# A change to a kernel

A Trainium2 kernel in raw Bass. Each change is traced through the code before it is run; then its result is given, and at the end why.

## The inputs

The reference program's inputs, by name, type and shape:

~~~text
x: float32 [8, 512, 512]
condB_theta: float32 [8]
condB_phi: float32 [8]
itok_B_34_63: int32 [8]
fside_Bx16xSxS_0: float32 [8, 16, 512, 512]
itok_B_0_15: int32 [8]
condB_dt: float32 [8]
mask_Bx1xSxS_bk0: bool [8, 1, 512, 512]
L1_cond_W_ada: float32 [512, 1024]
L1_cond_b_ada: float32 [1024]
L1_cond_Wq: float32 [512, 512]
L1_cond_bq: float32 [512]
L1_cond_Wk: float32 [512, 512]
L1_cond_bk: float32 [512]
L1_cond_Wv: float32 [512, 512]
L1_cond_bv: float32 [512]
L1_cond_Wo: float32 [512, 512]
L1_cond_bo: float32 [512]
L1_cond_W1: float32 [512, 2048]
L1_cond_b1: float32 [2048]
L1_cond_W2: float32 [2048, 512]
L1_cond_b2: float32 [512]
L1_cond_g2: float32 [512]
L1_cond_beta2: float32 [512]
L2_cond_down_W: float32 [128, 512]
L2_cond_down_b: float32 [128]
L2_cond_up_W: float32 [512, 128]
L2_cond_up_b: float32 [512]
L2_cond_expert_W: float32 [16, 128, 128]
L2_cond_expert_b: float32 [16, 128]
L2_cond_domain_emb: float32 [16, 128]
L2_cond_ln_gamma: float32 [512]
L2_cond_ln_beta: float32 [512]
L3_cond_A_grid: float32 [2, 512, 512]
L3_cond_B_grid: float32 [3, 512, 512]
~~~

## The kernel

This version passes the check below. Parts that the changes do not touch are left out, as marked.

~~~python
import math
from contextlib import ExitStack
import concourse.bass as bass
import concourse.mybir as mybir
# ... lines 5 to 10 stand in the diff
S = 512
D = 512
T = S // P
DT = D // P
HEADS = 16
DH = D // HEADS
GH = P // DH
GROUPS = HEADS // GH
STEPS = GROUPS * T
UNITS = STEPS * GH
FF = 2048
FT = FF // P
ADP = 128
EXPERTS = 16
MASKED = -1.0e30
EPS = 1e-5
HALF = D // 2
COND = 2 * D + 4
START = 1
# ... lines 30 to 34 left out
def apart(engine, passed):
    engine.sem_inc(passed, 1)
def identity(nc, pool, ident, zeroed):
    nc.gpsimd.memset(ident[:, :], 0.0).then_inc(zeroed, 1)
# ... lines 39 to 41 left out
def setup(nc, a, cond_dram, bias_dram):
    B = a["x"].shape[0]
    with ExitStack() as ctx:
        def sb(name, shape, dt=F32):
            return ctx.enter_context(nc.sbuf_tensor("su_" + name, shape, dt))
        def sem(name):
            return ctx.enter_context(nc.semaphore("su_" + name))
        ident = sb("ident", [P, P])
        w_ada = sb("w_ada", [P, DT, 2 * D])
        wo = sb("wo", [P, DT, D])
        bv = sb("bv", [P, DT])
        bo = sb("bo", [P, D])
# ... lines 54 to 62 left out
        cond = sb("cond", [B, COND])
        bias = sb("bias", [P, D])
# ... lines 65 to 67 left out
        small_in, wada_in, wo_in = sem("small_in"), sem("wada_in"), sem("wo_in")
        zeroed, ident_made, chain, waved = sem("zeroed"), sem("ident_made"), sem("chain"), sem("waved")
        turned, turned_out, cond_mm, bias_mm = sem("turned"), sem("turned_out"), sem("cond_mm"), sem("bias_mm")
        rows_done, stored = sem("rows_done"), sem("stored")
        SMALL = 7
        with nc.Block() as block:
            @block.sync
            def _(sp):
                sp.dma_start(step_i[:, :], a["itok_B_34_63"].rearrange("(b o) -> b o", o=1)).then_inc(small_in, 16)
                sp.dma_start(freqs[:, :], a["freqs"].partition_broadcast(B)).then_inc(small_in, 16)
# ... lines 78 to 80 left out
                sp.dma_start(b_ada[:, :], a["L1_cond_b_ada"].partition_broadcast(B)).then_inc(small_in, 16)
                sp.dma_start(w_ada[:, :, :], a["L1_cond_W_ada"].rearrange("(t p) n -> p t n", p=P)).then_inc(wada_in, 16)
                sp.dma_start(wo[:, :, :], a["L1_cond_Wo"].rearrange("(t p) n -> p t n", p=P)).then_inc(wo_in, 16)
                sp.dma_start(bv[:, :], a["L1_cond_bv"].rearrange("(t p) -> p t", p=P), allow_slow_non_contiguous=True).then_inc(wo_in, 16)
                sp.dma_start(bo[:, :], a["L1_cond_bo"].partition_broadcast(P)).then_inc(wo_in, 16)
                sp.wait_ge(rows_done, 2)
                sp.dma_start(cond_dram, cond[:, :]).then_inc(stored, 16)
                sp.dma_start(bias_dram, bias[:, :]).then_inc(stored, 16)
                sp.wait_ge(stored, 32)
            @block.gpsimd
            def _(pool):
                identity(nc, pool, ident, zeroed).then_inc(ident_made, 1)
            @block.vector
            def _(dve):
# ... lines 95 to 114 left out
                v.tensor_copy(silu_t[:, :, :].rearrange("p t b -> p (t b)"), ps_t[:, 0:DT * B]).then_inc(turned_out, 1)
                dve.wait_ge(cond_mm, 1)
                v.tensor_tensor(cond[:, 0:2 * D].rearrange("b (c n) -> b c n", c=2), ps_c[0:B, :, :],
                                b_ada[:, :].rearrange("b (c n) -> b c n", c=2), ALU.add).then_inc(chain, 1)
                dve.wait_ge(chain, done[0] + 1)
                v.tensor_scalar(cond[:, 0:D], cond[:, 0:D], 1.0, None, ALU.add).then_inc(chain, 1)
# ... lines 121 to 123 left out
                v.tensor_tensor(bias[:, :], ps_b[:, :], bo[:, :], ALU.add).then_inc(rows_done, 1)
                done_chain = done[0]
            @block.scalar
            def _(act):
# ... lines 128 to 133 left out
            def _(pe):
                pe.wait_ge(ident_made, 1)
                pe.wait_ge(waved, 2)
                for t in range(DT):
                    last = nc.tensor.transpose(ps_t[:, t * B:(t + 1) * B], silu[:, t * P:(t + 1) * P], ident[0:B, 0:B])
# ... lines 139 to 141 left out
                for c in range(2):
                    for t in range(DT):
                        last = nc.tensor.matmul(ps_c[0:B, c, :], silu_t[:, t, :], w_ada[:, t, c * D:(c + 1) * D],
                                                start=(t == 0), stop=(t == DT - 1))
                last.then_inc(cond_mm, 1)
                pe.wait_ge(wo_in, 48)
                for t in range(DT):
                    last = nc.tensor.matmul(ps_b[:, :], bv[:, t:t + 1].to_broadcast([P, P]), wo[:, t, :],
                                            start=(t == 0), stop=(t == DT - 1))
                last.then_inc(bias_mm, 1)
def attention(nc, a, cond_dram, bias_dram, x1_dram):
    B = a["x"].shape[0]
    with ExitStack() as ctx:
        def sb(name, shape, dt=F32):
            return ctx.enter_context(nc.sbuf_tensor("at_" + name, shape, dt))
        def sem(name):
            return ctx.enter_context(nc.semaphore("at_" + name))
# ... lines 159 to 165 stand in the diff
        x_in = sb("x_in", [P, T, D])
        cond = sb("cond", [P, COND])
        rot_a, rot_b = sb("rot_a", [P, D]), sb("rot_b", [P, D])
# ... lines 169 to 185 stand in the diff
        spoilt = [sb(f"spoilt{i}", [P, GH]) for i in range(2)]
        recip = [sb(f"recip{i}", [P, GH]) for i in range(2)]
        recip_b = [sb(f"recip_b{i}", [P, P]) for i in range(2)]
        ctx_t = sb("ctx_t", [P, GROUPS, S])
        ps_s = [bank(f"ps_s{i}") for i in range(2)]
        ps_p = [bank(f"ps_p{i}") for i in range(2)]
        ps_x = [bank(f"ps_x{i}") for i in range(2)]
        ps_m = [bank(f"ps_m{i}") for i in range(2)]
        weights_in, zeroed, ident_made, consts = sem("weights_in"), sem("zeroed"), sem("ident_made"), sem("consts")
        x_landed, cond_landed, mask_landed = sem("x_landed"), sem("cond_landed"), sem("mask_landed")
        bias_landed = [sem(f"bias_landed{i}") for i in range(RING)]
# ... lines 197 to 202 stand in the diff
        probs_turned = sem("probs_turned")
        turned_taken = [sem(f"turned_taken{i}") for i in range(2)]
        recip_made, recip_ready, recip_spread, recip_copied = sem("recip_made"), sem("recip_ready"), sem("recip_spread"), sem("recip_copied")
        spoil_chain = sem("spoil_chain")
# ... lines 207 to 252 stand in the diff
                    g_.tensor_tensor(rstd[:, :], moments[:, :, 1], eps[:, :], ALU.add).then_inc(mod_chain, 1)
                    pool.wait_ge(mod_chain, START + 4 * n + 1)
                    g_.tensor_tensor(rstd[:, :], rstd[:, :], power[:, :], ALU.pow).then_inc(rstd_made, 1)
                def modulate(n):
                    pool.wait_ge(norm_chain, START + NORM * n + NORM)
                    pool.wait_ge(rstd_made, n + 1)
                    scale = cond[:, 0:D].unsqueeze(1).to_broadcast([P, T, D])
                    shift = cond[:, D:2 * D].unsqueeze(1).to_broadcast([P, T, D])
                    g_.tensor_tensor(xn[:, :, :], xn[:, :, :], scale, ALU.mult).then_inc(mod_chain, 1)
                    pool.wait_ge(mod_chain, START + 4 * n + 2)
# ... lines 263 to 291 stand in the diff
                def link(ins):
                    ins.then_inc(norm_chain, 1)
                    k[0] += 1
                def ready():
                    dve.wait_ge(norm_chain, START + NORM * n + k[0])
                x4 = x_in[:, :, :].rearrange("p t (f c) -> p (t f) c", c=4)
                y4 = xn[:, :, :].rearrange("p t (f c) -> p (t f) c", c=4)
                sin, cos = cond[:, 2 * D:2 * D + 2], cond[:, 2 * D + 2:2 * D + 4]
                for c in range(2):
                    first, second = x4[:, :, 2 * c], x4[:, :, 2 * c + 1]
                    ready()
                    if c == 0:
                        dve.wait_ge(x_landed, 16 * n + 16)
                        dve.wait_ge(cond_landed, 16 * n + 16)
                    link(v.tensor_scalar(rot_a[:, :], second, sin[:, c:c + 1], None, ALU.mult))
                    yield
                    link(v.tensor_scalar(rot_b[:, :], first, sin[:, c:c + 1], None, ALU.mult))
                    yield
                    ready()
                    link(v.scalar_tensor_tensor(y4[:, :, 2 * c], first, cos[:, c:c + 1], rot_a[:, :], ALU.mult, ALU.add))
                    yield
                    link(v.scalar_tensor_tensor(y4[:, :, 2 * c + 1], second, cos[:, c:c + 1], rot_b[:, :], ALU.mult, ALU.subtract))
                    yield
                ready()
                for t in range(T):
                    link(v.bn_stats(stats[:, t, :], xn[:, t, :]))
                    yield
                ready()
                apart(dve, passed)
                for t in range(T):
                    link(v.bn_aggr(moments[:, t, :], stats[:, t, :]))
                yield
                yield
                yield
                yield
                dve.wait_ge(rstd_made, n + 1)
                ready()
                for t in range(T):
                    link(v.tensor_scalar(xn[:, t, :], xn[:, t, :], moments[:, t, 0:1], rstd[:, t:t + 1],
                                         ALU.subtract, ALU.mult))
                    yield
# ... lines 333 to 364 stand in the diff
                                  ps_p[u % 2][:, :]).then_inc(turned_taken[u % 2], 1)
                def reciprocal(b, s):
                    dve.wait_ge(probs_ready, UNITS * b + GH * (s + 1))
                    i = s % 2
                    n = 3 * (STEPS * b + s)
                    v.tensor_scalar(spoilt[i][:, :], neg_max[i][:, :], 1.0e10, None, ALU.mult).then_inc(recip_made, 1)
                    v.reciprocal(recip[i][:, :], sums[i][:, :]).then_inc(recip_made, 1)
                    dve.wait_ge(recip_made, n + 2)
                    v.scalar_tensor_tensor(spoilt[i][:, :], neg_max[i][:, :], 1.0e10, spoilt[i][:, :],
                                           ALU.mult, ALU.subtract).then_inc(recip_made, 1)
                    dve.wait_ge(recip_made, n + 3)
                    v.tensor_tensor(recip[i][:, :], recip[i][:, :], spoilt[i][:, :], ALU.add).then_inc(recip_ready, 1)
                def take_ctx(b, s):
                    g, t = s // T, s % T
                    dve.wait_ge(recip_copied, STEPS * b + s + 1)
                    v.tensor_tensor(ctx_t[:, g, t * P:(t + 1) * P], ps_x[s % 2][:, 0:P], recip_b[s % 2][:, :],
                                    ALU.mult).then_inc(ctx_taken, 1)
                def make_mask(n):
                    dve.wait_ge(mask_landed, 16 * n + 16)
# ... lines 384 to 396 stand in the diff
                            take_turned(b, t - 3)
# ... lines 398 to 434 stand in the diff
                                   ps_p[u % 2][:, :]).then_inc(turned_taken[u % 2], 1)
                def copy_recip(b, s):
# ... lines 437 to 457 stand in the diff
                        act.wait_ge(job_taken[i], START + NJ * b + NJ)
                    act.dma_start(x1_dram[b].rearrange("(p t) d -> p t d", t=T), residual[:, :, :]).then_inc(x1_stored, 16)
            @block.tensor
            def _(pe):
                def job(b, n, products):
                    i = n % 2
                    pe.wait_ge(job_taken[i], START + NJ * b + n // 2)
# ... lines 465 to 484 stand in the diff
                    pe.wait_ge(probs_ready, UNITS * b + u + 1)
# ... lines 486 to 492 stand in the diff
                    for i in range(2):
                        pe.wait_ge(turned_taken[i], START + (UNITS // 2) * b + 2 * s + 2)
                    pe.wait_ge(ctx_taken, STEPS * b + s + 1)
                    for t in range(T):
                        for h in range(GH):
                            col = g * P + h * DH
                            last = nc.tensor.matmul(ps_x[s % 2][h * DH:(h + 1) * DH, 0:P], v_sb[:, t, col:col + DH],
                                                    probs_t[s % 2][:, h, t, :], start=(t == 0), stop=(t == T - 1))
                    last.then_inc(ctx_ready, 1)
                    pe.wait_ge(recip_ready, STEPS * b + s + 1)
                    for h in range(GH):
                        last = nc.tensor.matmul(ps_x[s % 2][h * DH:(h + 1) * DH, P:2 * P],
                                                recip[s % 2][:, h:h + 1].to_broadcast([P, DH]), ident[:, :],
# ... lines 506 to 513 stand in the diff
                    for t in range(DT):
                        i = t % 2
                        pe.wait_ge(job_taken[i], START + NJ * b + t // 2)
                        for j in range(T):
                            last = nc.tensor.transpose(ps_m[i][:, j * P:(j + 1) * P], xn[:, j, t * P:(t + 1) * P], ident[:, :])
# ... lines 519 to 540 stand in the diff
        def sb(name, shape, dt=F32):
            return ctx.enter_context(nc.sbuf_tensor("ff_" + name, shape, dt))
        def sem(name):
            return ctx.enter_context(nc.semaphore("ff_" + name))
        def bank(name):
            return ctx.enter_context(nc.psum_tensor("ff_" + name, [P, 512], F32))
        ident = sb("ident", [P, P])
        w1, w2 = sb("w1", [P, DT, FF]), sb("w2", [P, FT, D])
        b1 = sb("b1", [P, FT])
        b2, g2, beta2 = sb("b2", [P, D]), sb("g2", [P, DT]), sb("beta2", [P, DT])
        down, down_t, down_b = sb("down", [P, D]), sb("down_t", [P, DT, ADP]), sb("down_b", [P, 1])
        up, up_t, up_b = sb("up", [P, DT, ADP]), sb("up_t", [P, D]), sb("up_b", [P, D])
# ... lines 553 to 563 left out
        power, eps = sb("power", [P, T]), sb("eps", [P, T])
# ... lines 565 to 575 left out
        weights_in, zeroed, ident_made = sem("weights_in"), sem("zeroed"), sem("ident_made")
        pick_chain, picked, consts = sem("pick_chain"), sem("picked"), sem("consts")
        setup_mm, setup_taken = sem("setup_mm"), sem("setup_taken")
        x1_landed, norm_chain, rstd_made, hidden_ready = sem("x1_landed"), sem("norm_chain"), sem("rstd_made"), sem("hidden_ready")
        filled = [sem(f"filled{i}") for i in range(4)]
        taken = [sem(f"taken{i}") for i in range(4)]
        x1_base, expert_chain = sem("x1_base"), sem("expert_chain")
        x2_base, y_chain, rstd_y_made, y_ready, y_stored = sem("x2_base"), sem("y_chain"), sem("rstd_y_made"), sem("y_ready"), sem("y_stored")
        passed = sem("passed")
        eps_chain, gamma_done = sem("eps_chain"), sem("gamma_done")
        JOB_H, JOB_1, JOB_2, JOB_X = 0, DT, DT + FT, DT + FT + T
        JOB_DOWN = JOB_X + DT
        JOB_MIX, JOB_UP = JOB_DOWN + 1, JOB_DOWN + 2
        JOBS = JOB_UP + T
        JOBS += -JOBS % 4
        NJ = JOBS // 4
        EMPTY = range(JOB_UP + T, JOBS)
        NORM = 3 * T
        Y_NORM = 3 * T
        WEIGHTS = 16
        with nc.Block() as block:
            @block.sync
            def _(sp):
                for counted in [*taken, y_stored, x2_base]:
                    sp.sem_inc(counted, START)
                def load(out, array, **how):
                    sp.dma_start(out, array, **how).then_inc(weights_in, 16)
# ... lines 603 to 617 left out
                sp.dma_start(gamma[:, :], a["L2_cond_ln_gamma"].partition_broadcast(P)).then_inc(consts, 16)
                sp.dma_start(beta[:, :], a["L2_cond_ln_beta"].partition_broadcast(P)).then_inc(consts, 16)
# ... lines 620 to 627 left out
                sp.wait_ge(y_stored, START + 16 * B)
                sp.wait_ge(x1_landed, 16 * B + 16)
            @block.gpsimd
            def _(pool):
                g_ = nc.gpsimd
                identity(nc, pool, ident, zeroed).then_inc(ident_made, 1)
                g_.memset(eps[:, :], EPS).then_inc(ident_made, 1)
                pool.wait_ge(ident_made, 2)
                g_.memset(power[:, :], -0.5).then_inc(eps_chain, 1)
                def inverse_deviation(n, out, source, ready, chain_before, made):
                    pool.wait_ge(ready, chain_before)
                    pool.wait_ge(eps_chain, n)
                    g_.tensor_tensor(out[:, :], source[:, :, 1], eps[:, :], ALU.add).then_inc(eps_chain, 1)
                    pool.wait_ge(eps_chain, n + 1)
                    g_.tensor_tensor(out[:, :], out[:, :], power[:, :], ALU.pow).then_inc(made, 1)
                def base_of_x2(b):
                    pool.wait_ge(norm_chain, NORM * b + NORM)
                    pool.wait_ge(x2_base, START + b)
                    pool.wait_ge(taken[(JOB_UP + T - 1) % 4], START + NJ * b)
                    g_.tensor_tensor(x2[:, :, :], x1[:, :, :], b2[:, :].unsqueeze(1).to_broadcast([P, T, D]),
                                     ALU.add).then_inc(x1_base, 1)
                pool.wait_ge(weights_in, 16 * WEIGHTS)
                inverse_deviation(1, rstd, moments, norm_chain, 2 * T, rstd_made)
                with pool.Fori(0, B) as b:
                    base_of_x2(b)
                    inverse_deviation(2 * b + 2, rstd, moments, norm_chain, NORM * b + NORM + 2 * T, rstd_made)
                    pool.wait_ge(filled[(JOB_X + DT - 1) % 4], NJ * b + (JOB_X + DT - 1) // 4 + 1)
                    g_.tensor_tensor(x2[:, :, :], x2[:, :, :], up_b[:, :].unsqueeze(1).to_broadcast([P, T, D]),
                                     ALU.add).then_inc(x2_base, 1)
                    inverse_deviation(2 * b + 3, rstd_y, moments_y, y_chain, Y_NORM * b + 2 * T, rstd_y_made)
                    pool.wait_ge(y_chain, Y_NORM * b + Y_NORM)
                    pool.wait_ge(consts, 32)
                    g_.tensor_tensor(y[:, :, :], y[:, :, :], gamma[:, :].unsqueeze(1).to_broadcast([P, T, D]),
                                     ALU.mult).then_inc(gamma_done, 1)
                    pool.wait_ge(gamma_done, b + 1)
                    g_.tensor_tensor(y[:, :, :], y[:, :, :], beta[:, :].unsqueeze(1).to_broadcast([P, T, D]),
                                     ALU.add).then_inc(y_ready, 1)
# ... lines 665 to 671 left out
            def normalise(dve, v, out, source, moments, rstd, chain):
                for t in range(T):
                    v.tensor_scalar(out[:, t, :], source[:, t, :], moments[:, t, 0:1], rstd[:, t:t + 1],
                                    ALU.subtract, ALU.mult).then_inc(chain, 1)
            @block.vector
            def _(dve):
# ... lines 678 to 683 left out
                dve.wait_ge(weights_in, 16 * WEIGHTS)
                dve.wait_ge(ident_made, 1)
# ... lines 686 to 705 left out
                dve.wait_ge(rstd_made, 1)
                normalise(dve, v, hidden, x1, moments, rstd, norm_chain)
                with dve.Fori(0, B) as b:
                    def take(job):
                        dve.wait_ge(filled[job % 4], NJ * b + job // 4 + 1)
# ... lines 711 to 749 left out
            def _(act):
                act.wait_ge(weights_in, 16 * WEIGHTS)
                with act.Fori(0, B) as b:
# ... lines 753 to 755 left out
                    for t in range(0, DT, 2):
                        nc.scalar.activation(ht[:, t, :], take(JOB_H + t), ACT.Identity, scale=g2[:, t:t + 1],
                                             bias=beta2[:, t:t + 1]).then_inc(taken[(JOB_H + t) % 4], 1)
                    for t in range(FT):
                        nc.scalar.activation(act_t[:, t, :], take(JOB_1 + t), ACT.Gelu_apprx_sigmoid,
                                             bias=b1[:, t:t + 1]).then_inc(taken[(JOB_1 + t) % 4], 1)
                    for t in range(0, DT, 2):
                        nc.scalar.copy(x2t[:, t, :], take(JOB_X + t)).then_inc(taken[(JOB_X + t) % 4], 1)
                    nc.scalar.activation(low[:, :], take(JOB_DOWN), ACT.Gelu,
                                         bias=down_b[:, 0:1]).then_inc(taken[JOB_DOWN % 4], 1)
            @block.tensor
            def _(pe):
# ... lines 768 to 821 left out
def stencil(nc, a, y_dram, edge_dram, ghost_dram, out_dram):
    B = a["x"].shape[0]
    W = D + 2
    with ExitStack() as ctx:
        def sb(name, shape, dt=F32):
            return ctx.enter_context(nc.sbuf_tensor("st_" + name, shape, dt))
        def sem(name):
            return ctx.enter_context(nc.semaphore("st_" + name))
        raw = [sb(f"raw{i}", [P, T, D]) for i in range(4)]
# ... lines 831 to 840 left out
        cols = sb("cols", [P, T, 2, W])
# ... lines 842 to 853 left out
        passed = sem("passed")
        LINKS = 24
        with nc.Block() as block:
            @block.sync
            def _(sp):
# ... lines 859 to 892 left out
            def _(pool):
                g_ = nc.gpsimd
# ... lines 895 to 907 left out
            def _(dve):
# ... lines 909 to 994 left out
def program(nc, a, out_dram):
    B = a["x"].shape[0]
    def scratch(name, shape):
        return nc.dram_tensor(name, shape, F32, kind="Internal").ap()
    cond_dram, bias_dram = scratch("cond_rows", [B, COND]), scratch("bias_rows", [P, D])
# ... lines 1000 to 1018 left out
~~~

## The check

Each version is built for the chip and then run in the instruction-level simulator with its race detector on. The run must end, and the outputs must be finite and agree with the reference within bounds. A version can fail by a data race, a semaphore race, a deadlock, NaN or inf, wrong values, a read of memory that it has not written, or a refusal by the build. The simulator fills memory that was never written with NaN and refuses most reads of bytes that still belong to an earlier tile.

## Change 1, to the kernel above

~~~diff
--- before.py
+++ after.py
@@ -5,6 +5,8 @@
 from concourse.alu_op_type import AluOpType as ALU
 ACT = mybir.ActivationFunctionType
 F32 = mybir.dt.float32
+F32R = mybir.dt.float32r
+BF16 = mybir.dt.bfloat16
 I32 = mybir.dt.int32
 U8 = mybir.dt.uint8
 P = 128
@@ -159,7 +161,9 @@
         def bank(name):
             return ctx.enter_context(nc.psum_tensor("at_" + name, [P, 512], F32))
         ident = sb("ident", [P, P])
-        wq, wk, wv, wo = (sb(n, [P, DT, D]) for n in ("wq", "wk", "wv", "wo"))
+        split = [[sb(f"{n}_{part}", [P, DT, D], F32R) for part in ("hi", "lo")] for n in ("wq", "wk", "wv")]
+        wq, wk, wv = split
+        wo = sb("wo", [P, DT, D])
         bq_raw, bq, bk = sb("bq_raw", [P, GROUPS]), sb("bq", [P, GROUPS]), sb("bk", [P, GROUPS])
         bo = sb("bo", [P, D])
         power, eps = sb("power", [P, T]), sb("eps", [P, T])
@@ -169,17 +173,19 @@
         stats = sb("stats", [P, T, 6])
         moments = sb("moments", [P, T, 2])
         rstd = sb("rstd", [P, T])
-        xn = sb("xn", [P, T, D])
+        xn = x_in
         residual = sb("residual", [P, T, D])
         mask_in = sb("mask_in", [P, T, S], U8)
-        masked_add = sb("masked_add", [P, T, S])
-        xt = sb("xt", [P, DT, S])
+        masked_add = sb("masked_add", [P, T, S], BF16)
+        xt = [sb(f"xt_{part}", [P, DT, S], F32R) for part in ("hi", "lo")]
         v_sb = sb("v_sb", [P, T, D])
-        qt = [sb(f"qt{i}", [P, S]) for i in range(2)]
-        kt = [sb(f"kt{i}", [P, S]) for i in range(2)]
-        RING = 4
+        q_parts = [sb(f"q_{part}", [P, S], F32R) for part in ("hi", "lo")]
+        k_parts = [sb(f"k_{part}", [P, S], F32R) for part in ("hi", "lo")]
+        q_stack = [sb(f"q_stack{i}", [P, GH, S], F32R) for i in range(2)]
+        k_stack = [sb(f"k_stack{i}", [P, GH, S], F32R) for i in range(2)]
+        RING = 8
         passed = ctx.enter_context(nc.semaphore("at_passed"))
-        probs = [sb(f"probs{i}", [P, GH, S]) for i in range(RING)]
+        probs = [sb(f"probs{i}", [P, S]) for i in range(RING)]
         probs_t = [sb(f"probs_t{i}", [P, GH, T, P]) for i in range(2)]
         neg_max = [sb(f"neg_max{i}", [P, GH]) for i in range(2)]
         sums = [sb(f"sums{i}", [P, GH]) for i in range(2)]
@@ -197,6 +203,8 @@
         mask_made, bias_masked = sem("mask_made"), sem("bias_masked")
         norm_chain, rstd_made, xn_ready, residual_made = sem("norm_chain"), sem("rstd_made"), sem("xn_ready"), sem("residual_made")
         mod_chain = sem("mod_chain")
+        rounded, weights_split = sem("rounded"), sem("weights_split")
+        stacked = [sem(f"stacked{i}") for i in range(2)]
         job_filled = [sem(f"job_filled{i}") for i in range(2)]
         job_taken = [sem(f"job_taken{i}") for i in range(2)]
         scores_ready, scores_biased, probs_ready = sem("scores_ready"), sem("scores_biased"), sem("probs_ready")
@@ -207,46 +215,66 @@
         ctx_ready, ctx_taken, x1_made, x1_stored = sem("ctx_ready"), sem("ctx_taken"), sem("x1_made"), sem("x1_stored")
         JOBS = 4 + T + 2 * GROUPS + T
         NJ = JOBS // 2
-        JOB_X, JOB_V, JOB_QK, JOB_O = 0, DT, DT + T, DT + T + 2 * GROUPS
+        JOB_X, JOB_QK, JOB_V, JOB_O = 0, DT, DT + 2, DT + T + 2 * GROUPS
+        PARTS = DT + 2 * GROUPS
+        STACKS = 16 * 4 * GH
         NORM = 8 + 3 * T
-        bias_dram_tiles = a["fside_Bx16xSxS_0"].rearrange("b (g h) (p t) k -> b g t p h k", h=GH, t=T)
-        def q_slot(g):
-            return (g - 1) * T * GH + 7
+        bias_dram_tiles = a["fside_Bx16xSxS_0"].rearrange("b h (p t) k -> b h t p k", t=T)
+        def job_q(g):
+            return JOB_QK if g == 0 else JOB_V + T + 2 * (g - 1)
+        def slot_q(g):
+            return (g - 1) * T * GH + 4
+        def slot_o(j):
+            return (STEPS - T + j + 3) * GH
         with nc.Block() as block:
             @block.sync
             def _(sp):
-                for counted in [*job_taken, *turned_taken, x1_stored, mod_chain, norm_chain]:
+                for counted in [*job_taken, *turned_taken, *stacked, x1_stored, mod_chain, norm_chain]:
                     sp.sem_inc(counted, START)
-                for w, n in ((wq, "Wq"), (wk, "Wk"), (wv, "Wv"), (wo, "Wo")):
+                def next_inputs(n):
+                    sp.dma_start(x_in[:, :, :], a["x"][n].rearrange("(p t) d -> p t d", t=T)).then_inc(x_landed, 16)
+                    sp.dma_start(cond[:, :], cond_dram[n].partition_broadcast(P)).then_inc(cond_landed, 16)
+                    sp.dma_start(mask_in[:, :, :], a["mask_Bx1xSxS_bk0"][n, 0].rearrange("(p t) k -> p t k", t=T)).then_inc(mask_landed, 16)
+                def stack(b, g, which):
+                    job = job_q(g) + which
+                    parts, out = ((q_parts, q_stack), (k_parts, k_stack))[which]
+                    sp.wait_ge(job_taken[job % 2], START + NJ * b + job // 2 + 1)
+                    apart(sp, passed)
+                    for h in range(GH):
+                        for row, part in enumerate(((0, 1, 0, 1), (0, 0, 1, 1))[which]):
+                            sp.dma_start(out[g % 2][row * DH:(row + 1) * DH, h, :],
+                                         parts[part][h * DH:(h + 1) * DH, :]).then_inc(stacked[which], 16)
+                next_inputs(0)
+                for w, n in ((residual, "Wq"), (ctx_t, "Wk"), (v_sb, "Wv"), (wo, "Wo")):
                     sp.dma_start(w[:, :, :], a["L1_cond_" + n].rearrange("(t p) n -> p t n", p=P)).then_inc(weights_in, 16)
                 sp.dma_start(bq_raw[:, :], a["L1_cond_bq"].rearrange("(t p) -> p t", p=P), allow_slow_non_contiguous=True).then_inc(weights_in, 16)
                 sp.dma_start(bk[:, :], a["L1_cond_bk"].rearrange("(t p) -> p t", p=P), allow_slow_non_contiguous=True).then_inc(weights_in, 16)
                 sp.dma_start(bo[:, :], bias_dram).then_inc(weights_in, 16)
-                def next_inputs(n):
-                    sp.dma_start(x_in[:, :, :], a["x"][n].rearrange("(p t) d -> p t d", t=T)).then_inc(x_landed, 16)
-                    sp.dma_start(cond[:, :], cond_dram[n].partition_broadcast(P)).then_inc(cond_landed, 16)
-                    sp.dma_start(mask_in[:, :, :], a["mask_Bx1xSxS_bk0"][n, 0].rearrange("(p t) k -> p t k", t=T)).then_inc(mask_landed, 16)
-                next_inputs(0)
                 with sp.Fori(0, B) as b:
                     following = sp.snap((b + 1) % B)
-                    for s in range(STEPS):
-                        if s == 4:
-                            sp.wait_ge(norm_chain, START + NORM * b + NORM)
+                    for u in range(UNITS):
+                        s, h = u // GH, u % GH
+                        for g in range(GROUPS):
+                            if u == (slot_q(g) + 8 if g else RING - 1):
+                                stack(b, g, 0)
+                            if u == (slot_q(g) + 12 if g else RING - 1):
+                                stack(b, g, 1)
+                        if u == 16:
+                            sp.wait_ge(residual_made, b + 1)
                             apart(sp, passed)
-                            sp.wait_ge(xn_ready, b + 1)
                             sp.wait_ge(mask_made, b + 1)
                             apart(sp, passed)
                             next_inputs(following)
-                        sp.wait_ge(probs_turned, UNITS * b + GH * (s + 1))
+                        sp.wait_ge(probs_turned, UNITS * b + u + 1)
                         apart(sp, passed)
-                        sp.dma_start(probs[s % RING][:, :, :], bias_dram_tiles[b, s // T, s % T]).then_inc(bias_landed[s % RING], 16)
+                        sp.dma_start(probs[u % RING][:, :], bias_dram_tiles[b, (s // T) * GH + h, s % T]).then_inc(bias_landed[u % RING], 16)
                 sp.wait_ge(x1_stored, START + 16 * B)
             @block.gpsimd
             def _(pool):
                 g_ = nc.gpsimd
                 identity(nc, pool, ident, zeroed).then_inc(ident_made, 1)
-                g_.memset(power[:, :], -0.5).then_inc(consts, 1)
-                g_.memset(eps[:, :], EPS).then_inc(consts, 1)
+                g_.memset(power[:, :], -0.5).then_inc(ident_made, 1)
+                g_.memset(eps[:, :], EPS).then_inc(ident_made, 1)
                 def inverse_deviation(n):
                     pool.wait_ge(norm_chain, START + NORM * n + 8 + 2 * T)
                     pool.wait_ge(mod_chain, START + 4 * n)
@@ -263,29 +291,29 @@
                     g_.tensor_tensor(xn[:, :, :], xn[:, :, :], shift, ALU.add).then_inc(xn_ready, 1)
                     pool.wait_ge(xn_ready, n + 1)
                     g_.nop().then_inc(mod_chain, 2)
-                def mask_step(b, s):
-                    if s == 0:
+                def mask_unit(b, u):
+                    if u == 0:
                         pool.wait_ge(mask_made, b + 1)
-                    pool.wait_ge(bias_landed[s % RING], 16 * (STEPS // RING) * b + 16 * (s // RING + 1))
-                    g_.tensor_tensor(probs[s % RING][:, :, :], probs[s % RING][:, :, :],
-                                     masked_add[:, s % T, :].unsqueeze(1).to_broadcast([P, GH, S]),
+                    pool.wait_ge(bias_landed[u % RING], 16 * (UNITS // RING) * b + 16 * (u // RING + 1))
+                    g_.tensor_tensor(probs[u % RING][:, :], probs[u % RING][:, :], masked_add[:, (u // GH) % T, :],
                                      ALU.add).then_inc(bias_masked, 1)
                 def residual_of(b):
                     pool.wait_ge(x1_stored, START + 16 * b)
                     g_.tensor_tensor(residual[:, :, :], xn[:, :, :], bo[:, :].unsqueeze(1).to_broadcast([P, T, D]),
                                      ALU.add).then_inc(residual_made, 1)
-                pool.wait_ge(consts, 3)
+                pool.wait_ge(ident_made, 3)
                 inverse_deviation(0)
                 modulate(0)
                 pool.wait_ge(weights_in, 16 * 7)
+                pool.wait_ge(weights_split, 6)
                 with pool.Fori(0, B) as b:
-                    for s in range(STEPS):
-                        mask_step(b, s)
-                        if s == 1:
+                    for u in range(UNITS):
+                        mask_unit(b, u)
+                        if u == 7:
                             residual_of(b)
-                        if s == 11:
+                        if u == 48:
                             inverse_deviation(b + 1)
-                        if s == 13:
+                        if u == 56:
                             modulate(b + 1)
             def norm_steps(dve, v, n):
                 k = [0]
@@ -333,32 +361,49 @@
             @block.vector
             def _(dve):
                 v = nc.vector
-                dve.wait_ge(weights_in, 16 * 7)
-                v.tensor_scalar(bq[:, :], bq_raw[:, :], DH ** -0.5, None, ALU.mult).then_inc(consts, 1)
                 dve.sem_inc(ctx_taken, 2)
                 for _ in norm_steps(dve, v, 0):
                     pass
-                def take_job(b, job, out, scale=None, bias=None, add=None):
+                dve.wait_ge(weights_in, 16 * 7)
+                v.tensor_scalar(bq[:, :], bq_raw[:, :], DH ** -0.5, None, ALU.mult).then_inc(consts, 1)
+                v.tensor_scalar(residual[:, :, :], residual[:, :, :], DH ** -0.5, None, ALU.mult).then_inc(consts, 1)
+                dve.wait_ge(consts, 2)
+                for k, (raw, (hi, lo)) in enumerate(zip((residual, ctx_t, v_sb), split)):
+                    v.tensor_copy(hi[:, :, :], raw[:, :, :]).then_inc(weights_split, 1)
+                    dve.wait_ge(weights_split, 2 * k + 1)
+                    v.tensor_tensor(lo[:, :, :], raw[:, :, :], hi[:, :, :].bitcast(F32), ALU.subtract).then_inc(weights_split, 1)
+                dve.wait_ge(weights_split, 6)
+                def take_job(b, job, out, add=None):
                     i = job % 2
                     dve.wait_ge(job_filled[i], NJ * b + job // 2 + 1)
                     if add is not None:
-                        return v.tensor_tensor(out, ps_m[i][:, :], add, ALU.add)
-                    if bias is not None:
-                        return v.tensor_scalar(out, ps_m[i][:, :], bias, None, ALU.add).then_inc(job_taken[i], 1)
-                    return v.tensor_copy(out, ps_m[i][:, :]).then_inc(job_taken[i], 1)
+                        v.tensor_tensor(out, ps_m[i][:, :], add, ALU.add).then_inc(job_taken[i], 1)
+                    else:
+                        v.tensor_copy(out, ps_m[i][:, :]).then_inc(job_taken[i], 1)
+                def take_rest(b, job, part, hi, lo, bias=None):
+                    dve.wait_ge(rounded, PARTS * b + part + 1)
+                    i = job % 2
+                    if bias is None:
+                        v.tensor_tensor(lo, ps_m[i][:, :], hi.bitcast(F32), ALU.subtract).then_inc(job_taken[i], 1)
+                    else:
+                        v.scalar_tensor_tensor(lo, ps_m[i][:, :], bias, hi.bitcast(F32), ALU.add,
+                                               ALU.subtract).then_inc(job_taken[i], 1)
+                def rest_q(b, g):
+                    take_rest(b, job_q(g), DT + 2 * g, q_parts[0][:, :], q_parts[1][:, :], bq[:, g:g + 1])
+                def rest_k(b, g):
+                    take_rest(b, job_q(g) + 1, DT + 2 * g + 1, k_parts[0][:, :], k_parts[1][:, :], bk[:, g:g + 1])
                 def bias_and_max(b, u):
                     s, h = u // GH, u % GH
                     dve.wait_ge(scores_ready, UNITS * b + u + 1)
-                    if h == 0:
-                        dve.wait_ge(bias_masked, STEPS * b + s + 1)
+                    dve.wait_ge(bias_masked, UNITS * b + u + 1)
                     apart(dve, passed)
-                    tile = probs[s % RING][:, h, :].rearrange("p (k t) -> p t k", t=T)
+                    tile = probs[u % RING][:, :].rearrange("p (k t) -> p t k", t=T)
                     v.tensor_tensor_reduce(tile, ps_s[u % 2][:, :].rearrange("p (t k) -> p t k", t=T), tile,
                                            -1.0, 3.0e38, ALU.add, ALU.min,
                                            neg_max[s % 2][:, h:h + 1]).then_inc(scores_biased, 1)
                 def take_turned(b, u):
                     s, h = u // GH, u % GH
-                    dve.wait_ge(probs_turned, UNITS * b + u + 1 + RING * GH)
+                    dve.wait_ge(probs_turned, UNITS * b + u + 1 + RING)
                     if h == 1:
                         dve.wait_ge(ctx_ready, STEPS * b + s + 1)
                     v.tensor_copy(probs_t[s % 2][:, h, :, :].rearrange("p t k -> p (t k)"),
@@ -384,13 +429,14 @@
                     v.tensor_scalar(masked_add[:, :, :], mask_in[:, :, :], MASKED, None, ALU.mult).then_inc(mask_made, 1)
                 make_mask(0)
                 with dve.Fori(0, B) as b:
-                    for t in (1, 3):
-                        take_job(b, JOB_X + t, xt[:, t, :])
+                    for t in range(DT):
+                        take_rest(b, JOB_X + t, t, xt[0][:, t, :], xt[1][:, t, :])
+                    rest_q(b, 0)
+                    rest_k(b, 0)
                     for t in (1, 3):
                         take_job(b, JOB_V + t, v_sb[:, t, :])
-                    take_job(b, JOB_QK + 1, kt[0][:, :], bias=bk[:, 0:1])
                     norm = None
-                    for t in range(UNITS + 8):
+                    for t in range(UNITS + 9):
                         if t < UNITS:
                             bias_and_max(b, t)
                         if t - 3 >= 0 and t - 3 < UNITS and (t - 3) % 2:
@@ -398,37 +444,48 @@
                         if t - 2 >= 0 and t - 2 < UNITS and (t - 2) % GH == GH - 1:
                             reciprocal(b, (t - 2) // GH)
                         for g in range(1, GROUPS):
-                            if t == q_slot(g) + 1:
-                                take_job(b, JOB_QK + 2 * g + 1, kt[g % 2][:, :], bias=bk[:, g:g + 1])
+                            if t == slot_q(g) + 1:
+                                rest_q(b, g)
+                            if t == slot_q(g) + 1 + GH:
+                                rest_k(b, g)
                         if t >= 8 and (t - 8) % GH == GH - 1:
                             take_ctx(b, (t - 8) // GH)
                         if t == 24:
-                            dve.wait_ge(residual_made, b + 1)
                             norm = norm_steps(dve, v, b + 1)
                         if norm:
                             next(norm, None)
                         if t == UNITS - 2:
-                            dve.wait_ge(bias_masked, STEPS * b + STEPS)
+                            dve.wait_ge(bias_masked, UNITS * b + UNITS)
                             make_mask(b + 1)
-                    dve.wait_ge(residual_made, b + 1)
-                    for t in range(T):
-                        i = (JOB_O + t) % 2
-                        take_job(b, JOB_O + t, residual[:, t, :], add=residual[:, t, :]).then_inc(job_taken[i], 1)
+                        for j in range(T):
+                            if t == slot_o(j):
+                                dve.wait_ge(residual_made, b + 1)
+                                take_job(b, JOB_O + j, residual[:, j, :], add=residual[:, j, :])
             @block.scalar
             def _(act):
-                def take_job(b, job, out, scale=1.0, bias=0.0):
+                def take_job(b, job, out):
                     i = job % 2
                     act.wait_ge(job_filled[i], NJ * b + job // 2 + 1)
-                    nc.scalar.activation(out, ps_m[i][:, :], ACT.Identity, scale=scale, bias=bias).then_inc(job_taken[i], 1)
+                    nc.scalar.copy(out, ps_m[i][:, :]).then_inc(job_taken[i], 1)
+                def round_job(b, job, out, bias=0.0):
+                    i = job % 2
+                    act.wait_ge(job_filled[i], NJ * b + job // 2 + 1)
+                    nc.scalar.activation(out, ps_m[i][:, :], ACT.Identity, bias=bias).then_inc(rounded, 1)
+                def round_q(b, g):
+                    act.wait_ge(stacked[0], START + STACKS * (GROUPS * b + g))
+                    round_job(b, job_q(g), q_parts[0][:, :], bq[:, g:g + 1])
+                def round_k(b, g):
+                    act.wait_ge(stacked[1], START + STACKS * (GROUPS * b + g))
+                    round_job(b, job_q(g) + 1, k_parts[0][:, :], bk[:, g:g + 1])
                 def exponent(b, u):
                     s, h = u // GH, u % GH
                     act.wait_ge(scores_biased, UNITS * b + u + 1)
-                    tile = probs[s % RING][:, h, :]
+                    tile = probs[u % RING][:, :]
                     nc.scalar.activation(tile, tile, ACT.Exp, scale=-1.0, bias=neg_max[s % 2][:, h:h + 1],
                                          accum_out=sums[s % 2][:, h:h + 1]).then_inc(probs_ready, 1)
                 def take_turned(b, u):
                     s, h = u // GH, u % GH
-                    act.wait_ge(probs_turned, UNITS * b + u + 1 + RING * GH)
+                    act.wait_ge(probs_turned, UNITS * b + u + 1 + RING)
                     if h == 0:
                         act.wait_ge(ctx_ready, STEPS * b + s + 1)
                     nc.scalar.copy(probs_t[s % 2][:, h, :, :].rearrange("p t k -> p (t k)"),
@@ -437,21 +494,24 @@
                     act.wait_ge(recip_spread, STEPS * b + s + 1)
                     act.wait_ge(ctx_taken, STEPS * b + s + 1)
                     nc.scalar.copy(recip_b[s % 2][:, :], ps_x[s % 2][:, P:2 * P]).then_inc(recip_copied, 1)
-                act.wait_ge(consts, 3)
+                act.wait_ge(consts, 1)
                 with act.Fori(0, B) as b:
-                    for t in (0, 2):
-                        take_job(b, JOB_X + t, xt[:, t, :])
+                    for t in range(DT):
+                        round_job(b, JOB_X + t, xt[0][:, t, :])
+                    round_q(b, 0)
+                    round_k(b, 0)
                     for t in (0, 2):
                         take_job(b, JOB_V + t, v_sb[:, t, :])
-                    take_job(b, JOB_QK, qt[0][:, :], scale=DH ** -0.5, bias=bq[:, 0:1])
                     for t in range(UNITS + 8):
                         if t < UNITS:
                             exponent(b, t)
                         if t - 3 >= 0 and t - 3 < UNITS and (t - 3) % 2 == 0:
                             take_turned(b, t - 3)
                         for g in range(1, GROUPS):
-                            if t == q_slot(g) + 1:
-                                take_job(b, JOB_QK + 2 * g, qt[g % 2][:, :], scale=DH ** -0.5, bias=bq[:, g:g + 1])
+                            if t == slot_q(g) + 1:
+                                round_q(b, g)
+                            if t == slot_q(g) + 1 + GH:
+                                round_k(b, g)
                         if t >= 8 and (t - 8) % GH == GH - 1:
                             copy_recip(b, (t - 8) // GH)
                     for i in range(2):
@@ -465,20 +525,21 @@
                     for k, (lhs, rhs) in enumerate(products):
                         last = nc.tensor.matmul(ps_m[i][:, :], lhs, rhs, start=(k == 0), stop=(k == len(products) - 1))
                     last.then_inc(job_filled[i], 1)
-                def project_qk(b, g):
+                def parts(left, l_at, right, r_at):
+                    return [(left[i][l_at], right[j][r_at]) for i, j in ((0, 0), (0, 1), (1, 0))]
+                def project(b, w, n, g):
                     cols = slice(g * P, (g + 1) * P)
-                    job(b, JOB_QK + 2 * g, [(wq[:, t, cols], xt[:, t, :]) for t in range(DT)])
-                    job(b, JOB_QK + 2 * g + 1, [(wk[:, t, cols], xt[:, t, :]) for t in range(DT)])
+                    job(b, n, [pair for t in range(DT)
+                               for pair in parts(w, (slice(None), t, cols), xt, (slice(None), t, slice(None)))])
                 def scores(b, u):
                     s, h = u // GH, u % GH
                     g, t = s // T, s % T
                     if s % T == 0 and h == 0:
                         for i in range(2):
-                            pe.wait_ge(job_taken[i], START + NJ * b + (JOB_QK + 2 * g) // 2 + 1)
+                            pe.wait_ge(stacked[i], START + STACKS * (GROUPS * b + g + 1))
                     if u >= 2:
                         pe.wait_ge(scores_biased, UNITS * b + u - 1)
-                    rows = slice(h * DH, (h + 1) * DH)
-                    nc.tensor.matmul(ps_s[u % 2][:, :], qt[g % 2][rows, t * P:(t + 1) * P], kt[g % 2][rows, :],
+                    nc.tensor.matmul(ps_s[u % 2][:, :], q_stack[g % 2][:, h, t * P:(t + 1) * P], k_stack[g % 2][:, h, :],
                                      start=True, stop=True).then_inc(scores_ready, 1)
                 def turn(b, u):
                     s, h = u // GH, u % GH
@@ -486,7 +547,7 @@
                     pe.wait_ge(turned_taken[u % 2], START + (UNITS // 2) * b + u // 2)
                     for t in range(T):
                         last = nc.tensor.transpose(ps_p[u % 2][:, t * P:(t + 1) * P],
-                                                   probs[s % RING][:, h, t:S:T], ident[:, :])
+                                                   probs[u % RING][:, t:S:T], ident[:, :])
                     last.then_inc(probs_turned, 1)
                 def context(b, s):
                     g = s // T
@@ -506,8 +567,9 @@
                                                 start=True, stop=True)
                     last.then_inc(recip_spread, 1)
                 pe.wait_ge(weights_in, 16 * 7)
-                pe.wait_ge(ident_made, 1)
-                pe.sem_inc(probs_turned, RING * GH)
+                pe.wait_ge(weights_split, 6)
+                pe.wait_ge(ident_made, 3)
+                pe.sem_inc(probs_turned, RING)
                 pe.sem_inc(ctx_ready, 2)
                 with pe.Fori(0, B) as b:
                     pe.wait_ge(xn_ready, b + 1)
@@ -519,22 +581,28 @@
                         last.then_inc(job_filled[i], 1)
                     for i in range(2):
                         pe.wait_ge(job_taken[i], START + NJ * b + 2)
+                    project(b, wq, job_q(0), 0)
+                    project(b, wk, job_q(0) + 1, 0)
                     for j in range(T):
-                        job(b, JOB_V + j, [(xt[:, t, j * P:(j + 1) * P], wv[:, t, :]) for t in range(DT)])
-                    project_qk(b, 0)
-                    for t in range(UNITS + 4):
+                        job(b, JOB_V + j, [pair for t in range(DT)
+                                           for pair in parts(xt, (slice(None), t, slice(j * P, (j + 1) * P)),
+                                                             wv, (slice(None), t, slice(None)))])
+                    for t in range(slot_o(T - 1) + 1):
                         for g in range(1, GROUPS):
-                            if t == q_slot(g):
-                                project_qk(b, g)
+                            if t == slot_q(g):
+                                project(b, wq, job_q(g), g)
+                            if t == slot_q(g) + GH:
+                                project(b, wk, job_q(g) + 1, g)
                         if t < UNITS:
                             scores(b, t)
                         if 0 <= t - 2 < UNITS:
                             turn(b, t - 2)
-                        if t >= 4 and (t - 4) % GH == GH - 1:
+                        if t >= 4 and (t - 4) % GH == GH - 1 and (t - 4) // GH < STEPS:
                             context(b, (t - 4) // GH)
-                    pe.wait_ge(ctx_taken, STEPS * b + STEPS + 2)
-                    for j in range(T):
-                        job(b, JOB_O + j, [(ctx_t[:, g, j * P:(j + 1) * P], wo[:, g, :]) for g in range(GROUPS)])
+                        for j in range(T):
+                            if t == slot_o(j):
+                                pe.wait_ge(ctx_taken, STEPS * b + STEPS - T + j + 1 + 2)
+                                job(b, JOB_O + j, [(ctx_t[:, g, j * P:(j + 1) * P], wo[:, g, :]) for g in range(GROUPS)])
 def feed_forward(nc, a, x1_dram, y_dram):
     B = a["x"].shape[0]
     with ExitStack() as ctx:
~~~

### Trace

1. The hunks, in order.
- Names: F32R and BF16 are added.
- Weights: wq, wk and wv become hi/lo pairs; wo stays F32.
- Tiles: `xn = x_in`; masked_add becomes BF16; xt, q_parts and k_parts are split; q_stack and k_stack are new; RING goes from 4 to 8, with probs `[P, S]` per unit.
- Semaphores: rounded, weights_split and stacked[2] are added.
- Indices: the job order becomes X, QK0, V, later QK, O, with new slot functions.
- SP: raw weights go into residual, ctx_t and v_sb; there are stack DMAs; bias is loaded per unit; next_inputs moves to u=16.
- Pool: ident_made counts to 3; mask_unit runs per unit; residual_of is at u=7, inverse_deviation at u=48, modulate at u=56.
- DVE: weight splitting, take_rest, per-unit bias waits, and O jobs inside the loop.
- ACT: round_job, and ring offsets of 8.
- PE: three-product projections, K=128 stacked scores, O jobs at slot_o.

2. Space. In KiB per partition: weight pairs 48, wo 8, x_in 8, residual 8, xt 16, v_sb 8, parts 8, stacks 32, probs 16, probs_t 16, ctx_t 8, masked_add 4, mask_in 2, rotations 4, cond about 4, bo 2, ident and recip_b 1.5. That is about 194 plus small tiles, under the usable 208 that the Trainium skill's SBUF page gives. No refusal for space.

3. Does the alias `xn = x_in` break the rotation? rot_a and rot_b are both made from the old pair. `ready()` waits for both before the first `scalar_tensor_tensor` writes `first`. The next writes `second` from `second` and rot_b, and does not reread `first`. The next input DMA waits `residual_made, b + 1`, the last pool read of xn. PE's transposes of xn precede the turns whose count SP has already waited on, and the tensor engine page has matmuls complete in order. The alias closes.

4. Raw weights. DVE reads residual, ctx_t and v_sb after `weights_in, 16 * 7`. PE and pool wait `weights_split, 6` before the loop, so later writers of these tiles follow the split. The in-place scale of residual is covered by `consts, 2`. The consts increments are now both DVE's, and ACT needs only the first, which makes bq.

5. Jobs and stacks. JOBS=20 and NJ=10. Jobs 4,5 are QK0, 6..9 V, 10..15 the other QK pairs, 16..19 O. Per group and side, 4 heads times 4 DMAs times 16 gives 256, equal to `STACKS = 16 * 4 * GH`. Rows q = (hi, lo, hi, lo) against k = (hi, hi, lo, lo) give all four products. ACT waits for the full earlier stack before overwriting the hi part, and DVE waits `rounded` before the lo part, also keeping the two apart on the ps_m bank. For group 1 the jobs are at PE t=4 and 8 and the stacks at SP u=12 and 16, needing 5 and 9 units of lookahead progress, before scores at t=16. This closes.

6. O jobs. slot_o(0)=60; PE waits ctx_taken 15, which is context 12 plus the initial 2. DVE does `take_ctx` for s=12 at t=59. slot_o(3)=72 lies within `range(UNITS + 9)`. No cycle here.

7. Does the smaller ring disturb the norm? The old ring held 4 steps of 4 heads, 16 units; the new one holds 8. SP loads unit u after `sp.wait_ge(probs_turned, UNITS * b + u + 1)`, with 8 counts given in advance by `pe.sem_inc(probs_turned, RING)`. Unit 48 at b=0 needs 49 counts, so 41 real turns: units 0 to 40.
Pool then runs `mask_unit(b, u)` for u=48, waiting on `bias_landed[0]`, and only afterwards `if u == 48: inverse_deviation(b + 1)`. So the second rstd_made increment needs unit 40 turned.

8. When does DVE need that rstd_made? The generator starts at t=24. Rotations take t=24 to 31 (eight yields) and bn_stats t=32 to 35. At t=36 all four bn_aggr are issued before the first of four bare yields, covering t=36 to 39. At t=40 `next(norm, None)` reaches `dve.wait_ge(rstd_made, n + 1)` with n=1, needing 2. Only inverse_deviation(0) has run, so the value is 1. Before it in that trip DVE has done bias_and_max(40) and take_turned(37). bias_and_max(41) is behind the wait.

9. Can unit 40 be turned while DVE stands there? PE trip 41: scores(41) needs scores_biased 40, met; turn(39) needs turned_taken[1] at START+19, met through unit 37. PE trip 42: scores(42) needs scores_biased 41, met by unit 40. Then turn(40) needs probs_ready 41, met by exponent(40), and `turned_taken[u % 2], START + (UNITS // 2) * b + u // 2`, that is START+20: even units 0 to 38 taken.
Unit 38 is even, so ACT takes it, at t=41 by `(t - 3) % 2 == 0`. In that trip ACT first issues `exponent(b, t)` for unit 41, whose wait is scores_biased 42. Only DVE's bias_and_max(41) supplies it.

10. Is another order possible? ACT's waits stand in its one program, so take_turned(38) cannot precede exponent(41). The cycle is: DVE at rstd_made 2; pool at bias_landed for unit 48; SP at probs_turned 49; PE at turned_taken[0] for unit 38; ACT at scores_biased 42; back to DVE. Could rstd_made get an increment elsewhere? In attention, its printed increment is in inverse_deviation, called at n=0 and at u=48. SP's count also checks: slot 48 % 8 = 0 is the buffer of unit 40, so the wait cannot be met sooner. In the old code pool reached its call after mask_step(11), which needed probs_turned 48 with 16 given, only 32 turns, before t=40. The old slack is gone.

11. Remaining places. make_mask(1) at t=62 waits for bias_masked 64, needing turn 55 from PE trip 57, and would close if reached. masked_add in BF16 holds 0 or about -1e30, in BF16's range. F32R tiles are written by engine copies with that output dtype and read by subtraction through `bitcast(F32)`; the Trainium skill does not say how that dtype rounds, and nothing printed makes a refusal there.

12. Weighing. The forecast is a hang in the first batch on every schedule: the five-party cycle at DVE trip 40 depends on program order and counts alone. No earlier race or refusal was found in the printed lines. The residual risk is an unseen operand rule for F32R, or a race met earlier.

Verdict before the run: it deadlocks (chance of passing: 3 in 100).

### Result

The version was refused by the build.

~~~text
ValueError: only gpsimd can initiate dmas that cast (dtypes that differ, or float32r to float32r), but attempted to cast in_=AP(tensor=SBTensorHandle(name='at_q_hi', shape=VecI64([128, 512]), dtype=dt.float32r, base_partition=0, manual_sbuf_range=None, manual_base_name=None, donated_from=None), offset=0, ap=[[512, 32], [1, 512]], const_val=None, runtime_checks=(), dep_tracking_offset=None) to out=AP(tensor=SBTensorHandle(name='at_q_stack0', shape=VecI64([128, 4, 512]), dtype=dt.float32r, base_partition=0, manual_sbuf_range=None, manual_base_name=None, donated_from=None), offset=0, ap=[[2048, 32], [1, 512]], const_val=None, runtime_checks=(), dep_tracking_offset=None)
  line 1071, in program: attention(nc, a, cond_dram, bias_dram, x1_dram)
  line 230, in attention: @block.sync
  line 259, in _: stack(b, g, 0)
  line 245, in stack: sp.dma_start(out[g % 2][row * DH:(row + 1) * DH, h, :],
~~~

## Trying a fix

The message refuses SP's first stack copy: `at_q_hi` and `at_q_stack0` are both float32r. The Trainium skill's DMA page says that a float32r source is read as float32, so a float32r destination always casts, which only GpSimd may issue. The change's F32R tiles in `stack` set it off; its k copies share that line. Both ends need a float32 view of the same bytes. That keeps the queue, the waits and all 16 copies per side.

The refusal hides the deadlock of trace steps 7 to 10, also mended here. The call at pool unit 48 needs unit 40 turned, but DVE trip 40 already waits for it. bn_aggr ends in DVE trip 36, so the call must come at unit 36 or later. Unit 40 needs only turn 32, hence DVE trip 33.

~~~diff
--- before.py
+++ after.py
@@ -243,6 +243,6 @@
                     for h in range(GH):
                         for row, part in enumerate(((0, 1, 0, 1), (0, 0, 1, 1))[which]):
-                            sp.dma_start(out[g % 2][row * DH:(row + 1) * DH, h, :],
-                                         parts[part][h * DH:(h + 1) * DH, :]).then_inc(stacked[which], 16)
+                            sp.dma_start(out[g % 2][row * DH:(row + 1) * DH, h, :].bitcast(F32),
+                                         parts[part][h * DH:(h + 1) * DH, :].bitcast(F32)).then_inc(stacked[which], 16)
                 next_inputs(0)
                 for w, n in ((residual, "Wq"), (ctx_t, "Wk"), (v_sb, "Wv"), (wo, "Wo")):
@@ -312,5 +312,5 @@
                         if u == 7:
                             residual_of(b)
-                        if u == 48:
+                        if u == 40:
                             inverse_deviation(b + 1)
                         if u == 56:
~~~

Float32 on both sides makes the stack DMA a plain copy with unchanged bytes and counts. With the pool call at unit 40, units 0 to 40 are masked before the pool waits for the bn_aggr results of DVE trip 36, so that trip is reachable and `rstd_made` arrives for trip 40. No space or semaphore total moves. The risk left is a rule that float32r matmul operands be written as float32r, or a race or numeric fault not yet reached. Chance of passing: 66 in 100.

The patched version passed the check.

The run confirms that the build accepts the stack copies and that both hunks together pass; the patched version was not run on a chip. The views cure the fault, a barred cast becoming a plain copy, and give up neither a copy nor a product. No run tested `if u == 40:` alone, nor showed the deadlock. The account of the deadlock given with the fix omits that SP at unit 48 first stops in `stack(b, 3, 1)`.

## Why change 1 failed

The deciding rule stands on the Trainium skill's DMA page: a cast during a DMA needs GpSimd as the issuer, and dtype labels alone can make a cast of equal types. Before the change no such DMA existed. `qt` and `kt` were float32 tiles that engines wrote and the matmul read in place, so SP issued no copy between SBUF tiles. Viewed as float32 on both sides, the same 4-byte elements move uncast.

On a chip. The build refuses this version, so no program exists and nothing reaches a chip.

The trace in hindsight. Step 5 checked counts, rows and order of the stack DMAs but never their operand dtypes against the issuing engine. Step 11 wrote "F32R tiles are written by engine copies with that output dtype", overlooking that `q_stack` and `k_stack` are written by SP DMAs alone. It then closed with "nothing printed makes a refusal there", which is false: the `F32R` declarations beside `sp.dma_start` show it.

The deadlock of steps 7 to 10 stands by the printed counts but was never run: unit 48 needs 41 real turns, while DVE waits for `rstd_made` 2 at t=40. Step 10 names the wrong wait for SP, though. At u=48, which is `slot_q(3) + 12`, SP first issues `stack(b, 3, 1)`. That stack waits on `job_taken` for job 15, which DVE increments only in `rest_k(b, 3)` at t=41, so DVE, pool and SP already form a cycle, without the five parties that step 12 counts. The patched version calls `inverse_deviation(b + 1)` at `u == 40`, needing 33 real turns and no stack of group 3.

The build comes before any execution, so step 12 ranked the faults wrongly, although it named an operand rule for F32R as a residual risk. A smaller slip: step 5 gives 5 and 9 units of progress for the stacks of group 1. Each stack is issued before its own unit's wait, so those at u=12 and u=16 need 4 and 8 real turns.

To carry over. When a change turns tiles into float32r, list every DMA that touches them with its issuing engine and both dtypes: by the DMA page, a float32r destination is a cast and is allowed only from GpSimd. Settle such operand rules before ranking a possible deadlock first.
